# A change to a kernel

A Trainium2 kernel in raw Bass. Each change is traced through the code before it is run; then its result is given, and at the end why.

## The inputs

From the reference program:

~~~python
kernel_name = 'mk_adaln_d1_jaxref_r8_fc0b66'
~~~

The reference program's inputs, by name, type and shape:

~~~text
L0_attn_x: float32 [8, 1024, 128]
L0_attn_ln1_w: float32 [128]
L0_attn_ln1_b: float32 [128]
L0_attn_q_w: float32 [64, 128]
L0_attn_q_b: float32 [64]
L0_attn_k_w: float32 [64, 128]
L0_attn_k_b: float32 [64]
L0_attn_v_w: float32 [128, 128]
L0_attn_v_b: float32 [128]
L0_attn_o_w: float32 [128, 128]
L0_attn_o_b: float32 [128]
L0_attn_ln2_w: float32 [128]
L0_attn_ln2_b: float32 [128]
L0_attn_f1_w: float32 [512, 128]
L0_attn_f1_b: float32 [512]
L0_attn_f2_w: float32 [128, 512]
L0_attn_f2_b: float32 [128]
L0_ffn_gate_w: float32 [16, 128]
L0_ffn_gate_bias: float32 [16]
L0_ffn_w1: float32 [16, 64, 128]
L0_ffn_w2: float32 [16, 128, 64]
L0_ffn_w3: float32 [16, 64, 128]
L0_ffn_ws1: float32 [64, 128]
L0_ffn_ws2: float32 [128, 64]
L0_ffn_ws3: float32 [64, 128]
L0_c: float32 [8, 128]
L0_wmod: float32 [128, 768]
~~~

## The kernel

This version passes the check below. Parts that the changes do not touch are left out, as marked.

~~~python
from contextlib import ExitStack
import concourse.bass as bass
from concourse import mybir
F32 = mybir.dt.float32
F32R = mybir.dt.float32r
BF16 = mybir.dt.bfloat16
ALU = mybir.AluOpType
ACT = mybir.ActivationFunctionType
AX = mybir.AxisListType
P = 128
D = 128
F = 64
NSEQ = 8
STEPS = 8
TILES = 4
W = TILES * P
E = 16
NG = 4
UNITS = 8
ALLU = UNITS + 1
# ... lines 21 to 26 left out
MLP_SLOT = 6
LATE = 3
# ... lines 29 to 32 left out
ROW_SA, ROW_CA, ROW_GA = range(3)
def layer_kernel(nc, a):
    x_v = a["x"].rearrange("(q s t p) d -> q s p t d", q=2, s=STEPS, t=TILES)
    out_v = a["out"].rearrange("(q s t p) d -> q s p t d", q=2, s=STEPS, t=TILES)
    with ExitStack() as ctx:
        def sb(name, shape, dt=F32):
            return ctx.enter_context(nc.sbuf_tensor(name, shape, dt))
# ... lines 40 to 46 left out
        carry = sb("carry", [P, STEPS])
# ... lines 48 to 51 left out
        ob_row = sb("ob_row", [P, D])
# ... lines 53 to 57 left out
        modr = sb("modr", [P, 3, NSEQ, D])
# ... lines 59 to 61 left out
        vb_row = sb("vb_row", [P, D])
        f1bias = sb("f1bias", [P, FC])
        wqk = sb("wqk", [P, P])
        wv = sb("wv", [P, D])
# ... lines 66 to 68 left out
        w1_h = sb("w1_h", [P, ALLU, P], F32R)
        w1_l = sb("w1_l", [P, ALLU, P], F32R)
        w3_h = sb("w3_h", [P, UNITS, P], F32R)
        w3_l = sb("w3_l", [P, UNITS, P], F32R)
        w2 = sb("w2", [P, ALLU, P])
        xa = sb("xa", [P, 2, TILES, D])
        xb = sb("xb", [P, 2, TILES, D])
        u = sb("u", [P, 2, TILES, D])
        h = sb("h", [P, 2, TILES, D])
        hb = sb("hb", [P, 2, TILES, D])
        u1 = sb("u1", [P, 2, TILES, D])
        u1T = sb("u1T", [P, 2, W])
        rqk = sb("rqk", [P, 2, W])
        qT = sb("qT", [P, W])
        kT = sb("kT", [P, W])
        kt = sb("kt", [P, TILES, P])
        v1 = sb("v1", [P, 2, TILES, D + 1])
# ... lines 86 to 92 stand in the diff
        u2T_l = sb("u2T_l", [P, 2, W], F32R)
        gf = sb("gf", [P, GF, W])
        y2 = sb("y2", [P, 2, W])
        xg = sb("xg", [P, 2, TILES, D])
        X = sb("X", [P, 2, TILES, D])
        Xo = sb("Xo", [P, 2, TILES, D])
        h2T = sb("h2T", [P, 2, W])
        h2_h = sb("h2_h", [P, 2, W], F32R)
        h2_l = sb("h2_l", [P, 2, W], F32R)
# ... lines 102 to 122 left out
        gu = sb("gu", [P, LATE, W])
# ... lines 124 to 126 left out
        o = sb("o", [P, 2, TILES, D])
# ... lines 128 to 130 left out
        psA, psB, psC, psY = psAB[:, 0, :], psAB[:, 1, :], psCY[:, 0, :], psCY[:, 1, :]
        psR = ps("psR", [P, 2, W])
        psP = ps("psP", [P, 2, W])
        banks = [psA[:, :], psB[:, :], psC[:, :], psY[:, :], psR[:, 0, :], psR[:, 1, :], psP[:, 0, :], psP[:, 1, :]]
# ... lines 135 to 137 left out
            return (psAB if s == 0 and t % 2 else psP)[:, :, 0:P]
        def sums_of(s, t):
            return psCY if s == 0 and t % 2 else psR
# ... lines 141 to 147 stand in the diff
            return psP[:, q, :] if p else (psA, psB)[q][:, :]
        def qk_bank(p, q):
            return psP[:, q, :] if p > 1 else (psC[:, :], psY[:, :] if p else psR[:, 1, :])[q]
# ... lines 151 to 168 left out
        names = """u_ready h_ready hb_ready u1_ready u1T_ps u1T_ready qk_ps qk_relu qT_ready
            kT_ready v_ps v_ready kt_ps kt_ready sc_ps sc_ready num_ps den_ready rden_ready x1_ready state_sum
            state_ready u2_ready u2b_ready u2T_ps u2hi u2lo x1_gated xg_ready f1_ps gelu_done f2_ps y2_ready
            y2T_ps X_ready Xo_ready u3_ready u3b_ready u3T_ps h2_ready h2hi h2lo gate_ps tanh_done route comb_ready
            comb_ps w1_ps w3_ps silu_done gu_ready hid_ready w2_ps y_ready
            yT_ps out_ready""".split()
        S = {n: sem(n) for n in names}
        (u_ready, h_ready, hb_ready, u1_ready, u1T_ps, u1T_ready, qk_ps, qk_relu, qT_ready,
         kT_ready, v_ps, v_ready, kt_ps, kt_ready, sc_ps, sc_ready, num_ps, den_ready, rden_ready, x1_ready, state_sum,
         state_ready, u2_ready, u2b_ready, u2T_ps, u2hi, u2lo, x1_gated, xg_ready, f1_ps, gelu_done, f2_ps, y2_ready,
         y2T_ps, X_ready, Xo_ready, u3_ready, u3b_ready, u3T_ps, h2_ready, h2hi, h2lo, gate_ps, tanh_done, route, comb_ready,
         comb_ps, w1_ps, w3_ps, silu_done, gu_ready, hid_ready, w2_ps, y_ready,
# ... lines 181 to 188 left out
            iteration(STEPS - 1, None, None, None)
        row_order = sorted(range(NSEQ), key=lambda b: b % (NSEQ // 2))
        def seq(s, q):
# ... lines 192 to 210 stand in the diff
        raw_f1 = g
        raw_sh = hid
        raw_qk = wqk
# ... lines 214 to 221 left out
        SMALL = [(flat(wmod)[:, 0:6 * D], "wmod")]
        ATTN = [(vecs[:, :], "vecs"), (f1b[:, :], "f1b"), (raw_vw, "v_w"), (raw_owT, "o_wT"), (raw_qk[:, :], "qk_wT"), (ident[:, :], "ident"),
                (causal[:, :], "causal"), (carry[:, :], "carry"), (raw_f1[:, 0, :], "f1_wT"),
                (ob_row[:, :], "o_b_row"), (gb_row[:, :], "gate_b_row")]
        MOE = [(flat(raw_w1), "w1T"), (flat(raw_w3), "w3T"), (w2[:, 0:UNITS, :].rearrange("p a b -> p (a b)"), "w2T"),
               (raw_sh[:, 0, 0:P], "ws13T"), (w2[F:P, UNITS, :], "ws2T"), (f2[:, :, :].rearrange("p a b -> p (a b)"), "f2_wT"),
               (gate_w[:, :], "gate_wT"), (lower[:, :], "lower")]
        SPLITS = [(w[:, 0:UNITS, :].rearrange("p a b -> p (a b)"), l[:, 0:UNITS, :].rearrange("p a b -> p (a b)"), raw)
                  for w, l, raw in ((w1_h, w1_l, flat(raw_w1)), (w3_h, w3_l, flat(raw_w3)))]
        SPLITS += [(w1_h[:, UNITS, :], w1_l[:, UNITS, :], raw_sh[:, 0, 0:P])]
        block = ctx.enter_context(nc.Block())
        @block.sync
        def _(sp):
            def rows_of(view, q, s):
                return view[q, bass.ds(s, 1), :, :, :].rearrange("o p t d -> (o p) t d")
            def load_x(dst, loaded, s):
                for q in range(2):
                    sp.dma_start(dst[:, q, :, :], rows_of(x_v, q, s)).then_inc(loaded[q], 16)
            def get(places, done):
                for dst, name in places:
                    sp.dma_start(dst, a[name]).then_inc(done, 16)
            def spread(c, first, last):
                for i in range(first, last):
                    q, uu = i // UNITS, i % UNITS
                    if i >= RING:
                        sp.wait_ge(hid_ready, 2 * ALLU * c + position(c, 0, i - RING) + 1)
                    for k in range(2):
                        sp.dma_start(cbuf[F * k:F * k + F, i % RING, :],
                                     a["comb_rows"][2 * uu + k, q, :].partition_broadcast(F)).then_inc(cbuf_in[i % RING], 16)
            def comb_out(c):
                sp.wait_ge(combF_ready, c + 1)
                if c:
                    sp.wait_ge(hid_ready, 2 * ALLU * c - 1)
# ... lines 255 to 257 left out
            get([(cT[:, :], "cT")], cT_in)
            get(SMALL, small_in)
            load_x(xa, xa_in, 0)
            get(ATTN, attn_in)
            get(MOE, moe_in)
            sp.wait_ge(u_ready, 1)
            load_x(xa, xa_in, 1)
            def iteration(c, s, p, m):
# ... lines 266 to 273 left out
                if c is not None:
                    spread(c, 5, 2 * UNITS)
# ... lines 276 to 291 left out
        def _(pe):
            def product(out, w_h, w_l, x_h, x_l, start=True, stop=True):
                pe.matmul(out, w_h, x_h, start=start, stop=False)
                pe.matmul(out, w_l, x_h, start=False, stop=False)
                return pe.matmul(out, w_h, x_l, start=False, stop=stop)
# ... lines 297 to 299 left out
            for b in row_order:
                pe.matmul(banks[b][:, 0:3 * D], cspread[:, b // TILES, b % TILES, :], wm[:, 0:3 * D],
                          start=True, stop=True).then_inc(s_modr_ps, 1)
            pe.wait_ge(s_modr_cp, NSEQ - 2)
            for j in range(4):
                last = pe.matmul(psA[:, j * NSEQ:(j + 1) * NSEQ], wm[:, (2 + j) * D:(3 + j) * D], silu_c[:, :],
# ... lines 306 to 308 left out
            pe.matmul(psB[:, 0:D], raw_vw, raw_owT, start=True, stop=True)
            pe.matmul(psC[:, 0:1], raw_qk[:, :], vecs[:, LN1B:LN1B + 1], start=True, stop=True)
            for c in range(FC):
                last = pe.matmul(psC[:, 8 + c:9 + c], raw_f1[:, 0, c * P:(c + 1) * P], vecs[:, LN2B:LN2B + 1],
# ... lines 313 to 315 left out
            pe.matmul(psR[:, 0, 0:D], ln1b_sp, wvo, start=True, stop=False)
            pe.matmul(psR[:, 0, 0:D], vb_sp, raw_owT, start=False, stop=True).then_inc(s_vb_ps, 1)
# ... lines 318 to 326 left out
            def p_v(p, q):
                pe.wait_ge(u1T_ready, 2 * p + (q + 1 if p > 1 else 2))
                for t in range(TILES):
                    cols = slice(t * P, (t + 1) * P)
                    last = pe.matmul(v_bank(p, q)[:, cols], u1T[:, q, cols], wv[:, :], start=True, stop=True)
# ... lines 332 to 345 left out
            def a_scores(c, s, t):
# ... lines 347 to 352 left out
                elif s:
                    pe.wait_ge(sc_ready, TILES * s + t)
                elif t == 1:
# ... lines 356 to 358 left out
                cols = slice(t * P, (t + 1) * P)
                for q in range(2):
                    rows = slice(F * q, F * q + F)
                    last = pe.matmul(scores_of(s, t)[:, q, :], kT[rows, cols], qT[rows, cols], start=True, stop=True)
                last.then_inc(sc_ps, 1)
            def a_sums(s, t):
                nums, kv = nums_of(s, t), kv_of(s, t)
                if t == 0:
                    pe.wait_ge(v_ready, 2 * s + 2)
                    pe.wait_ge(state_ready, s + 1)
                    if not (isinstance(s, int) and s == 0):
                        pe.wait_ge(tanh_done, s)
                        pe.wait_ge(combF_ready, s)
                elif s:
# ... lines 373 to 381 stand in the diff
                    pe.matmul(nums[:, q, :], scT[:, t, q, :], v1[:, q, t, :], start=True, stop=False)
# ... lines 383 to 390 stand in the diff
                transposes(psR[:, q, :], un[:, q, :, :], u2T_ps)
            def a_f1(s, i):
                q, j = i // FC, i % FC
# ... lines 394 to 397 left out
                product((psA, psB)[i % 2][:, :], f1_h[:, j, :], f1_l[:, j, :], u2T_h[:, q, :],
                        u2T_l[:, q, :]).then_inc(f1_ps, 1)
            def a_f1_pair(c, s):
                pe.wait_ge(u2hi, 2 * s + 1)
                for j, bank in enumerate((psA, psB)):
# ... lines 403 to 409 stand in the diff
                for j, bank in enumerate((psA, psB)):
                    pe.matmul(bank[:, :], f1_h[:, j, :], u2T_l[:, 0, :], start=False, stop=True).then_inc(f1_ps, 1)
            def a_f2(s, i):
                q, j = i // FC, i % FC
                pe.wait_ge(gelu_done, 2 * FC * s + i + 1)
                pe.matmul(psR[:, q, :], f2[:, j, :], gf[:, i % GF, :], start=(j == 0), stop=(j == FC - 1)).then_inc(f2_ps, 1)
            def a_y2T(s, q):
                pe.wait_ge(y2_ready, 2 * s + q + 1)
                for t in range(TILES):
                    last = pe.transpose(psR[:, q, t * P:(t + 1) * P], y2[:, q, t * P:(t + 1) * P], ident[:, :])
                last.then_inc(y2T_ps, 1)
            def a_transpose3(s, q):
                pe.wait_ge(u3b_ready if q else u3_ready, s + 1)
                transposes(psR[:, q, :], un[:, q, :, :], u3T_ps)
            def a_gate(s):
                for k in range(8):
                    if k % TILES == 0:
                        pe.wait_ge(h2_ready, 2 * s + 1 + k // TILES)
                    last = pe.matmul(psR[:, 0, k * E:(k + 1) * E], h2T[:, k // TILES, (k % TILES) * P:(k % TILES + 1) * P],
                                     gate_w[:, :], start=True, stop=True)
                last.then_inc(gate_ps, 1)
            def a_comb(s):
                pe.wait_ge(comb_ready, s + 1)
                pe.transpose(psR[:, 0, 0:P], comb[:, :, :].rearrange("p e k -> p (e k)"), ident[:, :]).then_inc(comb_ps, 1)
            def c_up(c, n, s):
                q, uu = unit(c, n)
                if n % ALLU == 0:
# ... lines 437 to 461 stand in the diff
                if n == ALLU:
                    pe.wait_ge(y_ready, 2 * c + 1)
                if n == 0 and s is None:
                    pe.wait_ge(out_ready, 2 * c)
                rows = slice(0, P) if uu < UNITS else slice(F, P)
                pe.matmul(psY[:, :], w2[rows, uu, :], hid[rows, (2 * ALLU * c + n) % HIDS, :], start=(n % ALLU == 0),
                          stop=(n % ALLU == ALLU - 1)).then_inc(w2_ps, 1)
# ... lines 469 to 488 left out
            def iteration(c, s, p, m):
                for n in range(2 * ALLU + 2):
                    mlp = n == MLP_SLOT and s is not None
                    shared = unit(c, n)[1] == UNITS
                    if mlp:
# ... lines 494 to 496 left out
                        for i in range(2 * FC + 2):
                            if i == 0:
                                a_f1_pair(c, s)
                            elif 2 <= i < 2 * FC:
# ... lines 501 to 519 left out
                    if c is not None and 1 <= n < 2 * ALLU and not mlp:
# ... lines 521 to 549 left out
                    if p is not None and n == 2 * ALLU + 1:
# ... lines 551 to 571 left out
        def _(act):
            act.wait_ge(cT_in, 16)
            act.activation(silu_c[:, :], cT[:, :], ACT.Silu).then_inc(s_silu, 1)
            def normalise(dst, src, name, q):
                for t in range(TILES):
                    k = q * TILES + t
                    last = act.activation(dst[:, q, t, :], src[:, q, t, :], ACT.Identity, scale=rstd[name][:, k:k + 1],
# ... lines 579 to 582 left out
            def modulation_copies(first, last):
                for i in range(first, last):
                    b = row_order[i]
                    act.wait_ge(s_modr_ps, i + 1)
                    act.activation(modr[:, :, b, :], banks[b][:, 0:3 * D].rearrange("p (r d) -> p r d", r=3),
# ... lines 588 to 604 left out
            def p_kt(p):
                act.wait_ge(kt_ps, p + 1)
                act.activation(kt[:, :, :].rearrange("p t d -> p (t d)"), psP[:, 0, :], ACT.Copy).then_inc(kt_ready, 1)
# ... lines 608 to 613 left out
            def a_gelu(s, i):
# ... lines 615 to 617 left out
                act.activation(gf[:, i % GF, :], (psA, psB)[i % 2][:, :], ACT.Gelu,
                               bias=f1bias[:, i % FC:i % FC + 1]).then_inc(gelu_done, 1)
            def a_y2(s, q):
# ... lines 621 to 624 left out
                act.activation(y2[:, q, :], psR[:, q, :], ACT.Identity, scale=modc[:, GA, bass.ds(b, 1)],
                               bias=gaf2b[:, bass.ds(b, 1)]).then_inc(y2_ready, 1)
            def a_h2(s, q):
                act.wait_ge(u3T_ps, 2 * s + q + 1)
                b = seq(s, q)
                act.activation(h2T[:, q, :], psR[:, q, :], ACT.Identity, scale=modc[:, CB, bass.ds(b, 1)],
                               bias=modc[:, SB, bass.ds(b, 1)]).then_inc(h2_ready, 1)
            def a_h2hi(s, q):
                act.wait_ge(h2_ready, 2 * s + q + 1)
                act.activation(h2_h[:, q, :], h2T[:, q, :], ACT.Copy).then_inc(h2hi, 1)
            def a_tanh(s):
                act.wait_ge(gate_ps, s + 1)
                act.activation(th[:, :, :].rearrange("p k e -> p (k e)"), psR[:, 0, 0:8 * E], ACT.Tanh,
                               scale=0.5).then_inc(tanh_done, 1)
            def a_combF(s):
                act.wait_ge(comb_ps, s + 1)
                if s:
                    act.wait_ge(combD_in, 16 * s)
                act.activation(combF[:, :], psR[:, 0, 0:P], ACT.Copy).then_inc(combF_ready, 1)
# ... lines 644 to 657 stand in the diff
                               scale=modc[:, GB, bass.ds(seq(c, q), 1)]).then_inc(y_ready, 1)
            tables_of(ACT.Exp)
            modulation_copies(0, NSEQ)
# ... lines 661 to 672 left out
            def iteration(c, s, p, m):
                for n in range(2 * ALLU + 2):
                    if n == MLP_SLOT and s is not None:
# ... lines 676 to 682 left out
                    else:
                        if c is not None and n == ALLU + 2:
                            c_y(c, 0)
                        if c is not None and 1 <= n < 2 * ALLU:
# ... lines 687 to 713 left out
                    if c is not None and n == (2 if c == LAST else 1):
# ... lines 715 to 724 left out
        def _(pool):
# ... lines 726 to 729 left out
            def inv_std(name, s):
                pool.wait_ge(mv_done[name], s + 1)
                pool.tensor_tensor(ve[name][:, :], mv[name][:, :, 1], eps[:, :], ALU.add).then_inc(ve_done[name], 1)
                pool.tensor_tensor(negm[name][:, :], mv[name][:, :, 0], minus[:, :], ALU.mult).then_inc(negm_done[name], 1)
                pool.wait_ge(ve_done[name], s + 1)
                pool.tensor_tensor(rstd[name][:, :], ve[name][:, :], expo[:, :], ALU.pow).then_inc(rstd_done[name], 1)
                pool.wait_ge(negm_done[name], s + 1)
                pool.wait_ge(rstd_done[name], s + 1)
                pool.tensor_tensor(shift[name][:, :], negm[name][:, :], rstd[name][:, :], ALU.mult).then_inc(shift_done[name], 1)
            def modrow(r, s, q):
                row = modr[:, r, bass.ds(seq(s, q), 1), :]
                return row.to_broadcast([P, TILES, D])
            def p_hb(s, p, q):
                pool.wait_ge(h_ready, 2 * p + 2)
                if s is not None:
                    pool.wait_ge(x1_ready, TILES * s + TILES)
                pool.tensor_tensor(hb[:, q, :, :], h[:, q, :, :], wide(ob_row[:, :]), ALU.add).then_inc(hb_ready, 1)
            def a_gate_x1(s, q):
                pool.wait_ge(x1_ready, TILES * s + TILES)
                pool.tensor_tensor(xg[:, q, :, :], x1[:, q, :, :], modrow(ROW_GA, s, q), ALU.mult).then_inc(x1_gated, 1)
            def a_mix(s, q):
                pool.wait_ge(x1_gated, 2 * s + q + 1)
                pool.wait_ge(xb_in[q], 16 * s + 16)
                pool.tensor_tensor(xg[:, q, :, :], xg[:, q, :, :], xb[:, q, :, :], ALU.add).then_inc(xg_ready, 1)
            def a_h2lo(s, q):
                pool.wait_ge(h2hi, 2 * s + q + 1)
                pool.tensor_tensor(h2_l[:, q, :], h2T[:, q, :], h2_h[:, q, :].bitcast(F32), ALU.subtract).then_inc(h2lo, 1)
            inv_std("x", 0)
            inv_std("h", 0)
            pool.wait_ge(attn_in, 16 * len(ATTN))
            pool.wait_ge(u1_ready, 2)
            for q in range(2):
                p_hb(None, 0, q)
# ... lines 763 to 769 left out
            inv_std("x", 1)
            split_lo(1)
            def iteration(c, s, p, m):
                for n in range(2 * ALLU + 2):
                    if s is not None and n == 4:
                        inv_std("x1", s)
                    if s is not None and n == MLP_SLOT and c is not None:
                        pool.wait_ge(u2_ready, s + 1)
                    if p is not None and n == MLP_SLOT and c is not None:
                        p_hb(s, p, 0)
                        p_hb(s, p, 1)
                    if m is not None and n == MLP_SLOT and c is not None:
                        inv_std("x", m)
                        pool.wait_ge(h_ready, 2 * m + 2)
                    if s is not None and n == MLP_SLOT:
                        if c is None:
                            pool.wait_ge(u2_ready, 1)
# ... lines 787 to 792 stand in the diff
                            pool.wait_ge(s_modr, NSEQ // 2 + 1 + s // 2)
                        a_gate_x1(s, 0)
                        a_mix(s, 0)
# ... lines 796 to 811 stand in the diff
        def _(dve):
            link = [0]
            def chain(ins):
# ... lines 815 to 824 left out
            def normalise(dst, src, name, q):
                for t in range(TILES):
                    k = q * TILES + t
                    last = dve.tensor_scalar(dst[:, q, t, :], src[:, q, t, :], mv[name][:, k, 0:1],
                                             rstd[name][:, k:k + 1], ALU.subtract, ALU.mult)
                return last
            def m_stats(m, k):
                if k % TILES == 0:
                    dve.wait_ge(xa_in[k // TILES], 16 * m + 16)
# ... lines 834 to 842 stand in the diff
                                                        in1=modr[:, ROW_CA, seq(m, q), :], op0=ALU.subtract, op1=ALU.mult)
                    if m or q:
                        last.then_inc(u_ready, 1)
            def m_h(m, q):
                dve.wait_ge(rstd_done["x"], m + 1)
                if m:
                    dve.wait_ge(hb_ready, 2 * m)
                dve.wait_ge(u_ready, 2 * m + q if m else 1)
                for t in range(TILES):
                    k = q * TILES + t
                    last = dve.scalar_tensor_tensor(out=h[:, q, t, :], in0=u[:, q, t, :], scalar=rstd["x"][:, k:k + 1],
                                                    in1=modr[:, ROW_SA, seq(m, q), :], op0=ALU.mult, op1=ALU.add)
                last.then_inc(h_ready, 1)
            def p_stats(p, q):
                dve.wait_ge(h_ready, 2 * p + q + 1)
                for t in range(TILES):
                    last = bn("h", h[:, q, t, :], q * TILES + t)
                if q:
                    last.then_inc(st_done["h"], 1)
                    aggregate("h", p)
# ... lines 863 to 868 left out
            def p_v(p, q):
                dve.wait_ge(v_ps, 2 * p + q + 1)
                dve.tensor_tensor(v1[:, q, :, 0:D], v_bank(p, q).rearrange("p (t d) -> p t d", t=TILES),
                                  wide(vb_row[:, :]), ALU.add).then_inc(v_ready, 1)
            def p_elu_half(q, k):
                dve.wait_ge(qk_relu, q + 1)
                own, rows = slice(F * q, F * q + F), slice(F * k, F * k + F)
                dve.scalar_tensor_tensor(out=(qT, kT)[k][own, :], in0=eqk[q][rows, :], scalar=1.0, in1=rqk[rows, q, :],
                                         op0=ALU.min, op1=ALU.add).then_inc(kT_ready if k else qT_ready, 1)
            def p_elu(p, q):
# ... lines 879 to 881 left out
                own = slice(F * q, F * q + F)
                for k, dst in enumerate((qT, kT)):
                    rows = slice(F * k, F * k + F)
                    dve.scalar_tensor_tensor(out=dst[own, :], in0=eqk[q][rows, :], scalar=1.0, in1=rqk[rows, q, :],
                                             op0=ALU.min, op1=ALU.add).then_inc(kT_ready if k else qT_ready, 1)
# ... lines 887 to 892 stand in the diff
                if t == 0:
                    dve.wait_ge(hb_ready, 2 * s + 2)
                    dve.wait_ge(state_ready, s + 1)
# ... lines 896 to 903 stand in the diff
                dve.wait_ge(rden_ready, n)
                for q in range(2):
# ... lines 906 to 915 stand in the diff
                    last = bn("x1", x1[:, q, t, :], q * TILES + t)
                if t == TILES - 1:
                    last.then_inc(st_done["x1"], 1)
# ... lines 919 to 921 left out
            def a_u2hi(s, q):
                dve.wait_ge(u2T_ps, 2 * s + q + 1)
                dve.tensor_copy(u2T_h[:, q, :], psR[:, q, :]).then_inc(u2hi, 1)
            def a_u2lo(s, q):
                dve.wait_ge(u2hi, 2 * s + q + 1)
                dve.tensor_tensor(u2T_l[:, q, :], psR[:, q, :], u2T_h[:, q, :].bitcast(F32), ALU.subtract).then_inc(u2lo, 1)
            def a_X(s, q):
# ... lines 929 to 934 left out
                dve.tensor_tensor(X[:, q, :, :], psR[:, q, :].rearrange("p (t d) -> p t d", t=TILES), xg[:, q, :, :],
                                  ALU.add).then_inc(X_ready, 1)
# ... lines 937 to 945 left out
            def a_route(s, link):
# ... lines 947 to 958 left out
                if link == 0:
                    dve.tensor_scalar(score[:, :, :], th[:, :, :], 0.5, 0.5, ALU.mult, ALU.add)
                    last = dve.scalar_tensor_tensor(out=biased[:, :, :], in0=th[:, :, :], scalar=0.5, in1=wide(gb_row[:, :], 8),
                                                    op0=ALU.mult, op1=ALU.add)
                elif link == 1:
                    last = dve.tensor_reduce(gmax[:, :], biased[:, :, :].rearrange("p k (g e) -> p (k g) e", g=NG), AX.X, ALU.max)
                elif link == 2:
                    dve.tensor_tensor(gt[:, :, :, :], other, own, ALU.is_gt)
                    last = dve.tensor_tensor(ge[:, :, :, :], other, own, ALU.is_ge)
                elif link == 3:
                    last = dve.tensor_tensor(ge_f, ge_f, low, ALU.mult)
                elif link == 4:
                    last = dve.tensor_tensor(gt_f, gt_f, ge_f, ALU.max)
                elif link == 5:
                    last = dve.tensor_reduce(rank[:, :], gt[:, :, :, :].rearrange("p k g e -> p (k g) e"), AX.X, ALU.add)
                elif link == 6:
                    last = dve.tensor_scalar(penalty[:, :, :].rearrange("p k g -> p (k g)"), rank[:, :], 1.5, MASKED,
                                             ALU.is_ge, ALU.mult)
                elif link == 7:
                    pen = penalty[:, :, :].unsqueeze(3).to_broadcast([P, 8, NG, E // NG])
                    last = dve.tensor_tensor(cand[:, :, 0:E].rearrange("p k (g e) -> p k g e", g=NG),
                                             biased[:, :, :].rearrange("p k (g e) -> p k g e", g=NG), pen, ALU.add)
                elif link == 8:
                    for k in range(8):
                        last = dve.max(top[:, k, :], cand[:, k, 0:E])
                elif link == 9:
                    last = dve.memset(top[:, :, 4:8], SENTINEL)
                elif link == 10:
                    for k in range(8):
                        last = dve.match_replace(marked[:, k, :], top[:, k, :], cand[:, k, :], CHOSEN)
                else:
                    dve.scalar_tensor_tensor(out=comb[:, :, :].rearrange("p e k -> p k e"), in0=marked[:, :, 0:E], scalar=CHOSEN / 2,
                                             in1=score[:, :, :], op0=ALU.is_ge, op1=ALU.mult).then_inc(comb_ready, 1)
                    return
                last.then_inc(route, 1)
            def ring_wait(c, q, uu):
                i = UNITS * q + uu
                dve.wait_ge(cbuf_in[i % RING], 2 * 16 * (2 * c + i // RING + 1))
            def hid_of(c, n):
                g_n = 2 * ALLU * c + n
                if g_n >= HIDS:
                    dve.wait_ge(w2_ps, g_n - HIDS + 1)
                return hid[:, g_n % HIDS, :]
            def c_gu(c, n):
                q, uu = unit(c, n)
# ... lines 1004 to 1016 stand in the diff
            def c_hidden(c, n):
# ... lines 1018 to 1031 stand in the diff
                if isinstance(c, int) and c > 0:
                    dve.wait_ge(stored[q], 16 * c)
                dve.tensor_tensor(o[:, q, :, :], yT_of(q).rearrange("p (t d) -> p t d", t=TILES), Xo[:, q, :, :],
                                  ALU.add).then_inc(out_ready, 1)
            def sign_of(v, sign):
                chain(dve.tensor_scalar(sign, v, 0.0, 2.0, ALU.is_ge, ALU.mult))
                chain(dve.tensor_scalar(sign, sign, 1.0, None, ALU.subtract))
            def clamp(v, sign):
                chain(dve.tensor_tensor(v, v, sign, ALU.mult))
# ... lines 1041 to 1047 stand in the diff
            for k in range(8):
                m_stats(0, k)
            aggregate("x", 0)
            def modulation_rows(pair):
                dve.wait_ge(s_modr_cp, 2 * pair + 2)
                for b in row_order[2 * pair:2 * pair + 2]:
                    last = dve.tensor_scalar(modr[:, ROW_CA, b, :], modr[:, ROW_CA, b, :], 1.0, None, ALU.add)
# ... lines 1055 to 1057 left out
            m_u(0)
            for q in range(2):
                m_h(0, q)
            for q in range(2):
                p_stats(0, q)
            dve.wait_ge(attn_in, 16 * len(ATTN))
            dve.wait_ge(s_fold_ps, 1)
            chain(dve.tensor_copy(wvo, psB[:, 0:D]))
# ... lines 1066 to 1068 left out
            dve.tensor_tensor(bqk[:, :], psC[:, 0:1], vecs[:, QKB:QKB + 1], ALU.add)
            dve.tensor_tensor(f1bias[:, :], psC[:, 8:8 + FC], f1b[:, :], ALU.add)
            dve.tensor_copy(modc[:, :, :], psA[:, 0:4 * NSEQ].rearrange("p (j b) -> p j b", j=4))
            dve.tensor_scalar(wqk[:, :], wqk[:, :], vecs[:, LN1W:LN1W + 1], None, ALU.mult).then_inc(s_weights, 1)
# ... lines 1073 to 1077 left out
            chain(dve.tensor_copy(vb_row[:, :], psR[:, 0, 0:D]))
            dve.tensor_scalar(wv[:, :], wvo, vecs[:, LN1W:LN1W + 1], None, ALU.mult).then_inc(s_weights, 1)
            sign_rows = h2T[:, :, :].rearrange("p a (b d) -> p (a b) d", d=D)
            def gate_rows(r):
                rows, signs = modr[:, ROW_GA, r::NSEQ // 2, :], sign_rows[:, r::NSEQ // 2, :]
                sign_of(rows, signs)
                clamp(rows, signs).then_inc(s_modr, 1)
            gate_rows(0)
            dve.tensor_scalar(gb_row[:, :], gb_row[:, :], 0.5, None, ALU.add)
            chain(dve.tensor_scalar(modc[:, CB, :], modc[:, CB, :], 1.0, None, ALU.add))
# ... lines 1088 to 1090 left out
            dve.tensor_scalar(gaf2b[:, :], modc[:, GA, :], vecs[:, F2B:F2B + 1], None, ALU.mult)
# ... lines 1092 to 1103 left out
            def split_f1(part):
                hi, lo = f1_h[:, :, :].rearrange("p a b -> p (a b)"), f1_l[:, :, :].rearrange("p a b -> p (a b)")
                if part == 0:
                    chain(dve.tensor_scalar(raw_f1[:, 0, :], raw_f1[:, 0, :], vecs[:, LN2W:LN2W + 1], None, ALU.mult))
                elif part == 1:
# ... lines 1109 to 1112 left out
            def iteration(c, s, p, m):
                for n in range(2 * ALLU + 2):
                    if n == MLP_SLOT and s is not None:
                        if c is None:
                            for q in range(2):
                                m_h(p, q)
                            p_stats(p, 0)
                            p_stats(p, 1)
                        if m is not None:
# ... lines 1122 to 1125 left out
                            if c is not None:
                                aggregate("x", m)
                                m_u(m)
                        if c is not None and c % 2 == 0 and s < LAST:
                            gate_rows(c // 2 + 1)
# ... lines 1131 to 1143 stand in the diff
                        a_stats3(s, 1)
                    if s is not None and n == 9:
                        aggregate("X", s)
                    if s is not None and 1 <= n < TILES - 1 and c is not None:
                        a_mask(s, n + 1)
                    if links:
                        a_route(s, links.pop(0))
# ... lines 1151 to 1157 stand in the diff
                    if m is not None and n == MLP_SLOT and c is None:
                        aggregate("x", m)
                    if s is not None and n < TILES:
                        a_x1(s, n)
                        a_x1stats(s, n)
                        if n == TILES - 1:
                            aggregate("x1", s)
                        if n < TILES - 1 and c is None:
# ... lines 1166 to 1175 stand in the diff
                    if s is not None and n == 4:
                        a_norm2(s)
                    if s is not None and n == 5:
# ... lines 1179 to 1182 left out
                        a_stats3(s, 0)
                        a_X(s, 1)
                    if p is not None and n == 11 and c is not None:
# ... lines 1186 to 1192 stand in the diff
                        p_elu(p, 0)
# ... lines 1194 to 1214 stand in the diff
def kernel(**inputs):
    import numpy as np
    import concourse.bacc as bacc
    from concourse.bass_utils import run_bass_kernel_spmd
    def get(name):
        return np.asarray(inputs["L0_" + name])
    qT, kT = get("attn_q_w").T, get("attn_k_w").T
    vecs = [get("attn_ln1_w"), get("attn_ln1_b"), get("attn_ln2_w"), get("attn_ln2_b"),
            np.concatenate([get("attn_q_b"), get("attn_k_b")]), get("attn_v_b"), get("attn_f2_b")]
    chunks = lambda wT: wT.reshape(-1, P, wT.shape[1]).transpose(1, 0, 2).reshape(P, -1)
    w2 = get("ffn_w2").transpose(0, 2, 1).reshape(E * F, D)
    index = np.arange(P)
    group = np.arange(NG)
    arrays = {
        "x": get("attn_x").reshape(-1, D),
        "cT": get("c").T, "wmod": get("wmod"), "vecs": np.stack(vecs, axis=1),
        "f1b": get("attn_f1_b").reshape(FC, P).T,
        "v_w": get("attn_v_w"), "o_wT": get("attn_o_w").T,
        "qk_wT": np.concatenate([qT, kT], axis=1),
        "f1_wT": get("attn_f1_w").T, "f2_wT": chunks(get("attn_f2_w").T),
        "o_b": get("attn_o_b"), "gate_b": get("ffn_gate_bias"), "gate_wT": get("ffn_gate_w").T,
        "w1T": get("ffn_w1").reshape(E * F, D).T, "w3T": get("ffn_w3").reshape(E * F, D).T,
        "w2T": chunks(w2),
        "ws13T": np.concatenate([get("ffn_ws1").T, get("ffn_ws3").T], axis=1), "ws2T": get("ffn_ws2").T,
# ... lines 1239 to 1241 left out
        "carry": np.tile((np.arange(STEPS) % 2 == 0).astype(np.float32), (P, 1)),
# ... lines 1243 to 1254 left out
~~~

## The check

Each version is built for the chip and then run in the instruction-level simulator with its race detector on. The run must end, and the outputs must be finite and agree with the reference within bounds. A version can fail by a data race, a semaphore race, a deadlock, NaN or inf, wrong values, a read of memory that it has not written, or a refusal by the build. The simulator fills memory that was never written with NaN and refuses most reads of bytes that still belong to an earlier tile.

## Change 1, to the kernel above

~~~diff
--- before.py
+++ after.py
@@ -86,7 +86,7 @@
         scT = sb("scT", [P, TILES, 2, P])
         den = sb("den", [P, 2, 2])
         rden = sb("rden", [P, 2, 2])
-        state = sb("state", [P, D + 1])
+        state = sb("state", [P, 2, D + 1])
         x1 = sb("x1", [P, 2, TILES, D])
         un = sb("un", [P, 2, TILES, D])
         u2T_h = sb("u2T_h", [P, 2, W], F32R)
@@ -141,7 +141,7 @@
         def nums_of(s, t):
             return sums_of(s, t)[:, :, 0:D + 1]
         def kv_of(s, t):
-            return sums_of(s, t)[:, 0, D + 4:2 * D + 5]
+            return sums_of(s, t)[:, :, D + 4:2 * D + 5]
         def u1T_bank(p, q):
             return psP[:, q, :] if p else (psA, psB)[q][:, :]
         def v_bank(p, q):
@@ -192,19 +192,31 @@
             return s // 2 + NSEQ // 2 * q
         LAST = STEPS - 1
         def unit(c, n):
-            if c == LAST and n >= ALLU:
-                return 1, (n - ALLU - 1) % ALLU
+            if c == LAST:
+                return n // ALLU, (n % ALLU - 1) % ALLU
             return n // ALLU, n % ALLU
         def position(c, q, uu):
-            return uu if q == 0 else ALLU + uu + (c == LAST)
+            return ALLU * q + uu + (c == LAST)
+        def expert_ahead(c, n):
+            count = 2 * ALLU * c + n
+            while unit(*(divmod(count - 1, 2 * ALLU)))[1] == UNITS:
+                count -= 1
+            return count
+        def late(q, uu):
+            return q == 0 and uu < LATE
         def down_units(c, n):
             if c == LAST and n < MLP_SLOT:
-                return {4: (0, 1), 5: (2, 3)}.get(n, ())
+                return {2: (0,), 4: (1,), 5: (2, 3)}.get(n, ())
             if n < MLP_SLOT:
                 return {3: (0,), 4: (1, 2), 5: (3,)}.get(n, ())
+            if c != LAST and n <= MLP_SLOT + 1:
+                return (4, 5) if n == MLP_SLOT else ()
             return (n - 2,)
-        def shared_bank(c, q):
-            return psR[:, q, :] if c == LAST else psC[:, :]
+        def w3_bank(n):
+            return psC if n % 2 else psB
+        def freed(c, n):
+            count = 2 * ALLU * c + n - 1
+            return (gu_ready, LATE * c + unit(c, n - 2)[1] + 1) if n >= 2 and late(*unit(c, n - 2)) else (hid_ready, count)
         def wide(row, n=TILES):
             return row.unsqueeze(1).to_broadcast([P, n, row.shape[-1]])
         raw_w1, raw_w3 = X, Xo
@@ -373,9 +385,6 @@
                     pe.wait_ge(x1_ready, TILES * s + t)
                 elif t >= 2:
                     pe.wait_ge(x1_ready, t - 1)
-                for q in range(2):
-                    rows = slice(F * q, F * q + F)
-                    pe.matmul(kv[rows, :], kt[:, t, rows], v1[:, q, t, :], start=True, stop=True)
                 pe.wait_ge(sc_ready, TILES * s + t + 1)
                 cols = slice(t * P, (t + 1) * P)
                 for q in range(2):
@@ -383,8 +392,9 @@
                 if t:
                     pe.wait_ge(state_sum, TILES * s + t)
                 for q in range(2):
-                    rows = slice(F * q, F * q + F)
-                    last = pe.matmul(nums[:, q, :], qT[rows, cols], state[rows, :], start=False, stop=True)
+                    pe.matmul(nums[:, q, :], qT[:, cols], state[:, q, :], start=False, stop=True)
+                for q in range(2):
+                    last = pe.matmul(kv[:, q, :], kt[:, t, :], v1[:, q, t, :], start=True, stop=True)
                 last.then_inc(num_ps, 1)
             def a_transpose2(s, q):
                 pe.wait_ge(u2b_ready if q else u2_ready, s + 1)
@@ -403,7 +413,7 @@
                     if c is not None and j == 0:
                         pe.wait_ge(silu_done, 2 * ALLU * c + MLP_SLOT)
                     if c is not None and j == 1:
-                        pe.wait_ge(hid_ready, 2 * ALLU * c + MLP_SLOT)
+                        pe.wait_ge(hid_ready, 2 * ALLU * c + MLP_SLOT - 1)
                     pe.matmul(bank[:, :], f1_h[:, j, :], u2T_h[:, 0, :], start=True, stop=False)
                     pe.matmul(bank[:, :], f1_l[:, j, :], u2T_h[:, 0, :], start=False, stop=False)
                 pe.wait_ge(u2lo, 2 * s + 1)
@@ -437,25 +447,22 @@
                     pe.wait_ge(h2hi, 2 * c + q + 1)
                     pe.wait_ge(h2lo, 2 * c + q + 1)
                 if uu == UNITS:
-                    if c != LAST:
-                        pe.wait_ge(hid_ready, 2 * ALLU * c + n)
-                    product(shared_bank(c, q), w1_h[:, uu, :], w1_l[:, uu, :], h2_h[:, q, :], h2_l[:, q, :]).then_inc(w1_ps, 1)
+                    pe.wait_ge(*freed(c, n))
+                    product(w3_bank(n)[:, :], w1_h[:, uu, :], w1_l[:, uu, :], h2_h[:, q, :], h2_l[:, q, :]).then_inc(w1_ps, 1)
                     return
                 first = isinstance(c, int) and c == 0 and n == 0
                 if first:
                     pe.wait_ge(gelu_done, 2 * FC)
                 else:
-                    pe.wait_ge(silu_done, 2 * ALLU * c + n - (uu == 0) - (uu == 0 and n == ALLU + 1))
+                    pe.wait_ge(silu_done, expert_ahead(c, n))
                 if n == MLP_SLOT and s is not None:
                     pe.wait_ge(gelu_done, 2 * FC * s + 2 * FC - 1)
                 product(psA[:, :], w1_h[:, uu, :], w1_l[:, uu, :], h2_h[:, q, :], h2_l[:, q, :]).then_inc(w1_ps, 1)
-                if not first and q == 0 and 1 <= uu <= LATE:
-                    pe.wait_ge(gu_ready, LATE * c + uu)
-                elif not first:
-                    pe.wait_ge(hid_ready, 2 * ALLU * c + n - (uu == 0) - (uu == 0 and n == ALLU + 1))
+                if not first:
+                    pe.wait_ge(*freed(c, n))
                 if n == MLP_SLOT and s is not None:
                     pe.wait_ge(gelu_done, 2 * FC * s + 2 * FC)
-                product(psB[:, :], w3_h[:, uu, :], w3_l[:, uu, :], h2_h[:, q, :], h2_l[:, q, :]).then_inc(w3_ps, 1)
+                product(w3_bank(n)[:, :], w3_h[:, uu, :], w3_l[:, uu, :], h2_h[:, q, :], h2_l[:, q, :]).then_inc(w3_ps, 1)
             def c_down(c, n, s):
                 q, uu = unit(c, n)
                 pe.wait_ge(hid_ready, 2 * ALLU * c + n + 1)
@@ -644,14 +651,15 @@
             def c_silu(c, n):
                 q, uu = unit(c, n)
                 act.wait_ge(w1_ps, 2 * ALLU * c + n + 1)
-                if 2 <= n < LATE + 2:
-                    act.wait_ge(gu_ready, LATE * c + n - 1)
+                back = unit(c, n - 2) if n >= 2 else (1, UNITS)
+                if late(*back):
+                    act.wait_ge(gu_ready, LATE * c + back[1] + 1)
                 elif c or n >= 2:
                     act.wait_ge(hid_ready, 2 * ALLU * c + n - 1)
                 if uu < UNITS:
                     act.activation(g[:, n % 2, :], psA[:, :], ACT.Silu).then_inc(silu_done, 1)
                 else:
-                    act.activation(g[F:P, n % 2, :], shared_bank(c, q)[0:F, :], ACT.Silu).then_inc(silu_done, 1)
+                    act.activation(g[F:P, n % 2, :], w3_bank(n)[0:F, :], ACT.Silu).then_inc(silu_done, 1)
             def c_y(c, q):
                 act.wait_ge(w2_ps, 2 * ALLU * c + ALLU * q + ALLU)
                 act.activation(y[:, :], psY[:, :], ACT.Copy,
@@ -787,6 +795,8 @@
                             for k in range(2, len(SPLITS)):
                                 split_lo(k)
                             pool.wait_ge(s_wlo, len(SPLITS))
+                            p_hb(s, p, 0)
+                            p_hb(s, p, 1)
                             inv_std("h", 1)
                             pool.wait_ge(u1_ready, 4)
                         if s % 2 == 0:
@@ -796,16 +806,16 @@
                         a_gate_x1(s, 1)
                         a_mix(s, 1)
                         if c is None:
-                            p_hb(s, p, 0)
-                            p_hb(s, p, 1)
                             inv_std("x", m)
                     if s is not None and n == 9:
                         inv_std("X", s)
+                        if m is not None and c is not None:
+                            inv_std("h", m)
                     if s is not None and n == 16:
                         a_h2lo(s, 0)
                     if c is not None and n == (3 if c == LAST else 1):
                         a_h2lo(c, 1)
-                if m is not None:
+                if m is not None and c is None:
                     inv_std("h", m)
             iterations(iteration)
         @block.vector
@@ -834,9 +844,9 @@
                 last = bn("x", xa[:, k // TILES, k % TILES, :], k)
                 if k == 7:
                     last.then_inc(st_done["x"], 1)
-            def m_u(m, halves=(0, 1)):
+            def m_u(m):
                 dve.wait_ge(mv_done["x"], m + 1)
-                for q in halves:
+                for q in range(2):
                     for t in range(TILES):
                         k = q * TILES + t
                         last = dve.scalar_tensor_tensor(out=u[:, q, t, :], in0=xa[:, q, t, :], scalar=mv["x"][:, k, 0:1],
@@ -887,6 +897,11 @@
             def a_mask(s, t):
                 dve.wait_ge(sc_ps, TILES * s + t + 1)
                 dve.tensor_tensor(scT[:, t, :, :], scores_of(s, t), wide(causal[:, :], 2), ALU.mult).then_inc(sc_ready, 1)
+            def add_state(kv):
+                for q in range(2):
+                    rows = slice(F * q, F * q + F)
+                    last = dve.tensor_tensor(state[rows, q, :], state[rows, q, :], kv[rows, q, :], ALU.add)
+                return last
             def a_x1(s, t):
                 n = TILES * s + t + 1
                 nums, kv = nums_of(s, t), kv_of(s, t)
@@ -896,8 +911,6 @@
                 dve.wait_ge(num_ps, n)
                 if t:
                     dve.wait_ge(state_sum, n - 1)
-                if t < TILES - 1:
-                    dve.tensor_tensor(state[:, :], state[:, :], kv, ALU.add).then_inc(state_sum, 1)
                 dve.tensor_scalar(den[:, t % 2, :], nums[:, :, D], ATTN_EPS, None, ALU.add).then_inc(den_ready, 1)
                 dve.wait_ge(den_ready, n)
                 dve.reciprocal(rden[:, t % 2, :], den[:, t % 2, :]).then_inc(rden_ready, 1)
@@ -906,10 +919,12 @@
                     last = dve.scalar_tensor_tensor(out=x1[:, q, t, :], in0=nums[:, q, 0:D], scalar=rden[:, t % 2, q:q + 1],
                                                     in1=hb[:, q, t, :], op0=ALU.mult, op1=ALU.add)
                 last.then_inc(x1_ready, 1)
-                if t == TILES - 1:
-                    dve.tensor_tensor(state[:, :], state[:, :], kv, ALU.add).then_inc(state_sum, 1)
+                if t < TILES - 1:
+                    add_state(kv).then_inc(state_sum, 1)
+                else:
+                    add_state(kv).then_inc(state_sum, 1)
                     dve.wait_ge(state_sum, n)
-                    dve.tensor_scalar(state[:, :], state[:, :], carry[:, bass.ds(s, 1)], None, ALU.mult).then_inc(state_ready, 1)
+                    dve.tensor_scalar(state[:, :, :], state[:, :, :], carry[:, bass.ds(s, 1)], None, ALU.mult).then_inc(state_ready, 1)
             def a_x1stats(s, t):
                 dve.wait_ge(x1_ready, TILES * s + t + 1)
                 for q in range(2):
@@ -1004,13 +1019,13 @@
                 dve.wait_ge(silu_done, 2 * ALLU * c + n + 1)
                 if uu == UNITS:
                     dst = hid_of(c, n)
-                    dve.tensor_tensor(dst[F:P, :], shared_bank(c, q)[F:P, :], g[F:P, n % 2, :], ALU.mult).then_inc(hid_ready, 1)
+                    dve.tensor_tensor(dst[F:P, :], w3_bank(n)[F:P, :], g[F:P, n % 2, :], ALU.mult).then_inc(hid_ready, 1)
                     return
                 if 2 * ALLU * c + n >= LATE:
                     dve.wait_ge(hid_ready, 2 * ALLU * c + n - LATE + 1)
-                if n < LATE:
+                if late(q, uu):
                     dve.wait_ge(w3_ps, 2 * UNITS * c + uu + 1)
-                    dve.tensor_tensor(gu[:, n % LATE, :], psB[:, :], g[:, n % 2, :], ALU.mult).then_inc(gu_ready, 1)
+                    dve.tensor_tensor(gu[:, n % LATE, :], w3_bank(n)[:, :], g[:, n % 2, :], ALU.mult).then_inc(gu_ready, 1)
                 else:
                     ring_wait(c, q, uu)
                     dve.tensor_tensor(gu[:, n % LATE, :], g[:, n % 2, :], cbuf[:, (UNITS * q + uu) % RING, :], ALU.mult).then_inc(gc_ready, 1)
@@ -1018,14 +1033,14 @@
                 q, uu = unit(c, n)
                 if uu == UNITS:
                     return
-                if n < LATE:
-                    dve.wait_ge(gu_ready, LATE * c + n + 1)
+                if late(q, uu):
+                    dve.wait_ge(gu_ready, LATE * c + uu + 1)
                     ring_wait(c, q, uu)
                     dve.tensor_tensor(hid_of(c, n), gu[:, n % LATE, :], cbuf[:, uu, :], ALU.mult).then_inc(hid_ready, 1)
                     return
                 dve.wait_ge(gc_ready, (2 * UNITS - LATE) * c + UNITS * q + uu - LATE + 1)
                 dve.wait_ge(w3_ps, 2 * UNITS * c + UNITS * q + uu + 1)
-                dve.tensor_tensor(hid_of(c, n), psB[:, :], gu[:, n % LATE, :], ALU.mult).then_inc(hid_ready, 1)
+                dve.tensor_tensor(hid_of(c, n), w3_bank(n)[:, :], gu[:, n % LATE, :], ALU.mult).then_inc(hid_ready, 1)
             def c_out(c, q):
                 dve.wait_ge(yT_ps, 2 * c + q + 1)
                 dve.wait_ge(Xo_ready, 16 * c + 16)
@@ -1041,7 +1056,7 @@
                 return dve.scalar_tensor_tensor(out=v, in0=v, scalar=0.25, in1=sign, op0=ALU.max, op1=ALU.mult)
             dve.memset(v1[:, :, :, D:D + 1], 1.0)
             dve.memset(cand[:, :, E:E + 4], SENTINEL)
-            dve.memset(state[:, :], 0.0).then_inc(state_ready, 1)
+            dve.memset(state[:, :, :], 0.0).then_inc(state_ready, 1)
             dve.wait_ge(s_silu, 1)
             dve.tensor_copy(flat(cspread).rearrange("p (b m) -> p b m", b=NSEQ),
                             silu_c[:, :].unsqueeze(2).to_broadcast([P, NSEQ, P])).then_inc(s_cb, 1)
@@ -1131,13 +1146,15 @@
                         if c is not None and m is not None:
                             m_h(m, 0)
                             m_h(m, 1)
+                            p_stats(m, 0)
+                            p_stats(m, 1)
                     links = list(range(*route_slots.get(n, (0, 0)))) if s is not None else []
                     if n == 2 * ALLU - 1:
                         while len(links) > 1:
                             a_route(s, links.pop(0))
-                    if c is not None and n == LATE:
-                        c_hidden(c, 1)
-                        c_hidden(c, 2)
+                    if c is not None and n == (LATE if c != LAST else LATE + 1):
+                        c_hidden(c, n - 2)
+                        c_hidden(c, n - 1)
                     if c is not None and 1 <= n < 2 * ALLU:
                         c_gu(c, n)
                     if s is not None and n == 8:
@@ -1151,7 +1168,7 @@
                     if s is not None and n == 5:
                         a_u2hi(s, 0)
                         a_u2lo(s, 0)
-                    if c is not None and LATE <= n < 2 * ALLU:
+                    if c is not None and (LATE if c != LAST else LATE + 1) <= n < 2 * ALLU:
                         c_hidden(c, n)
                     for link in links:
                         a_route(s, link)
@@ -1166,10 +1183,8 @@
                             split_f1(n)
                         if n == TILES - 1 and c is None:
                             m_u(p)
-                    if c is not None and n == LATE - 1:
-                        c_hidden(c, 0)
-                    if c is None and n == MLP_SLOT:
-                        m_u(m, (0,))
+                    if c is not None and n == (LATE - 1 if c != LAST else LATE):
+                        c_hidden(c, n - LATE + 1)
                     if p is not None and n == 4 and c is not None:
                         p_v(p, 0)
                         p_v(p, 1)
@@ -1186,7 +1201,7 @@
                         p_elu(p, 0)
                         p_elu(p, 1)
                     if c is None and n == 9:
-                        m_u(m, (1,))
+                        m_u(m)
                     if s is not None and n == 10:
                         a_norm3(s)
                     if c is None and n == 11:
@@ -1194,21 +1209,19 @@
                         p_elu(p, 1)
                         p_v(p, 0)
                         p_v(p, 1)
+                        m_h(m, 1)
                     if c is not None and n == 12:
                         c_out(c, 0)
-                    if c is None and n == 17:
-                        m_h(m, 0)
-                        m_h(m, 1)
-                    if m is not None and n == 17:
-                        p_stats(m, 0)
                     if p is not None and n == 18:
                         a_mask(p, 0)
                     if s is not None and n == 18:
                         c_gu(s, 0)
-                    if m is not None and n == 18:
-                        p_stats(m, 1)
                 if p is not None:
                     a_mask(p, 1)
+                if m is not None and c is None:
+                    m_h(m, 1)
+                    p_stats(m, 0)
+                    p_stats(m, 1)
                 if c is not None:
                     c_out(c, 1)
             iterations(iteration)
~~~

### Trace

1. Hunks in order.
- `state` grows to [P, 2, D+1]. `kv_of` spans both banks of the pair, columns 132 to 260.
- `unit`, `position` and `down_units` put the shared unit first in each half of the last step. `expert_ahead`, `late`, `w3_bank` and `freed` are new; w3 products alternate psB and psC.
- `a_sums`: kv matmuls follow the nums matmuls and use full rows.
- `a_f1_pair`: the psB wait falls by one.
- `c_up`, `c_silu`, `c_gu`, `c_hidden`: new bank and counts.
- Pool: at c None, `p_hb` moves before `inv_std("h", 1)`. In steady state `inv_std("h", m)` moves to n == 9.
- `m_u` loses `halves`. `add_state` is new and in `a_x1` stands after `x1_ready`.
- DVE iteration: in steady state `p_stats(m, ...)` moves to MLP_SLOT. At c None, `m_u(m)` is whole at n == 9, `m_h(m, 1)` is at n == 11, and `m_h(m, 1)`, `p_stats(m, 0)`, `p_stats(m, 1)` stand at the end.

2. State shape. kv[:, q, :] is kt[:, t, :] against v1[:, q, t, :], 128 partitions by 129 columns, ending at column 261 of 512, so it stays in one bank. `add_state` adds only rows 64q to 64q+63 of plane q; the memset zeroes both planes. The full-row product qT with state[:, q, :] therefore meets zeros in the other half's rows, and the result equals the old half-row matmul. The carry multiply keeps those zeros. The nums group closes before kv's `start=True`, and the Trainium skill's PSUM page says that flag clears bits, not data, so nums survive.

3. Does kv of tile t survive until it is read? PE for t+1 writes kv only after `pe.wait_ge(state_sum, TILES * s + t)`, which follows add_state of tile t-1 in this numbering. The bytes are safe. The bank is less clear: for s ≥ 1 every tile uses psR, and the first nums matmul waits only on `x1_ready` and `sc_ready`. `add_state` now comes after `x1_ready`, and `a_mask(s, t+1)` precedes `a_x1(s, t)`. PE may write columns 0 to 128 of psR while DVE reads columns 132 to 260. The PSUM page treats that overlap as a bank collision. The printed lines show no wait between them; whether the overlap occurs depends on timing and on left-out PE lines. This stays open as a possible B.

4. w3 banks. For c = 0, n = 0 uses psB, n = 1 psC, n = 2 psB. `freed(0, 2)`: n-2 = 0 is late, so `gu_ready` ≥ 1, the reader of psB at n = 0. `freed(0, 5)`: unit 3 is not late, so `hid_ready` ≥ 4, which counts n = 3 on psC. `freed(1, 0)`: `hid_ready` ≥ 17, which covers n = 16 on psB. The f1 wait of 18c + 5 covers n = 4, the last psB user before MLP_SLOT. Each count meets its reader.

5. psA. `expert_ahead(1, 0)`: count 18, previous unit is (1, 8), shared, so 17; silu of n = 16, psA's last reader, is required. `expert_ahead(0, 9)`: count 9, unit(0, 8) is shared, giving 8, the silu of n = 7. Both name the right reader.

6. Last step. unit(7, 0) = (0, 8), unit(7, 1) = (0, 0), unit(7, 9) = (1, 8), unit(7, 10) = (1, 0); position gives 1 for expert 0 and 10 for (1, 0). `c_gu(7, 0)` makes the first hid increment. `c_hidden(7, 1)` comes at n = 3, 2 and 3 at n = 4, then 4. `c_gu(7, 4)` reuses gu slot 1 and waits `hid_ready` ≥ 126 + 2 = 128, which `c_hidden(7, 1)` at n = 3 supplied. The downs go 0, 1, (2, 3), then 4 at n = 6, with none missed.

7. Downs before the last step: n = 6 yields (4, 5), n = 7 none, n = 8 yields 6. The sequence is whole. How n = 6 is called lies in left-out lines.

8. Pool moves. At c None, `hb_ready` ≥ 4 no longer implies `u1_ready` ≥ 4. Can `m_h(2, ·)` overwrite h while u1 of step 1 still reads it? `m_h` also waits `dve.wait_ge(rstd_done["x"], m + 1)` = 3, and Pool issues `inv_std("x", m)` after `pool.wait_ge(u1_ready, 4)`. That wait orders the old readers of h. In steady state `inv_std("h", m)` at n == 9 waits `mv_done["h"]`, fed by `p_stats(m, 1)` at MLP_SLOT; no cycle appears.

9. `m_h` at c None. Here s = 0, p = 1, m = 2. Loads of u: `m_u(2)` at n == 9 fills both halves and raises `u_ready` to 5. At n == 11 `m_h(2, 1)` waits `u_ready` ≥ 5, writes h[:, 1, :, :] and raises `h_ready` to 5. At the end `m_h(2, 1)` runs again, rewrites the same half from the same inputs, and raises `h_ready` to 6.

10. Who writes h[:, 0, :, :] for step 2? The removed block held `m_h(m, 0)` beside `m_h(m, 1)`. In the new text the only `m_h(m, 0)` stands under `if c is not None and m is not None`, which is false here. The `m_h(p, q)` loop at MLP_SLOT writes p = 1. A left-out call is unlikely: unchanged lines were there before too, and a second call would have added an `h_ready` count to the old total of two. Half 0 therefore keeps step 1's h.

11. Does anything hang or trap? `p_stats(2, 0)` waits `h_ready` ≥ 5 and `p_stats(2, 1)` waits 6; both are met. The next iteration's `p_hb` waits 2p+2 = 6, also met. The bytes were written, so no NaN or unwritten read arises. The stale half is finite: its statistics, u1, q, k, v and hb for sequence half q = 0 at step 2 are those of step 1. The output at step 2 of those sequences is built on the wrong rows, far outside any rounding bound. The repeated write of h[:, 1] brings the same values, DVE's own `route` waits stand between the two, and no reader takes that half between them.

12. Weighing. The stale h half occurs on every schedule and the counts hide it, so the run would end with finite but wrong rows. The psR overlap of step 3 is possible and would surface as B before the comparison if the detector meets it, but it hangs on timing and unseen lines. The forecast is wrong values, from `m_h(m, 1)` issued twice where half 0 is needed.

Verdict before the run: it gives wrong values (chance of passing: 3 in 100).

### Result

The version failed with a data race.

~~~text
PsumBankConflict: PSUM bank conflict (core 0): PE WRITE(psR) and the earlier DVE READ(psR) both use PSUM bank 4, partitions 0-31, and nothing orders them: the earlier instruction is DVE instruction #314 and engine PE is only synchronized with DVE instructions through #313.
Prior Instruction I-5446 : DVE TensorTensor out=[dt.float32@state_set:[[258, 64], [1, 129]]] in=[dt.float32@state_set:[[258, 64], [1, 129]], dt.float32@psR_set+132:[[1024, 64], [1, 129]]] op=AluOpType.add 
Current Instruction I-809 :  PE Matmult wait:S[sc_ready]>=6 out=[dt.float32@psR_set:[[1024, 128], [1, 129]]] in=[dt.float32@v1_set+129:[[1032, 128], [1, 129]], dt.float32@scT_set+256:[[1024, 128], [1, 128]]] start_tensor_calc=True stop_tensor_calc=False tile_size=(128, 128) tile_position=(0, 0) 
~~~

## Trying a fix

Step 3 found it: DVE #314 is `add_state` reading psR+132, q = 0, of s = 1, t = 0; PE, ordered only through #313, starts t = 1 (`sc_ready` 6 = 4 + 1 + 1) in bank 4. `x1_ready` must follow `add_state`. Step 10's missing `m_h(m, 0)` is mended too.

~~~diff
--- before.py
+++ after.py
@@ -912,4 +912,6 @@
                 if t:
                     dve.wait_ge(state_sum, n - 1)
+                if t < TILES - 1:
+                    add_state(kv).then_inc(state_sum, 1)
                 dve.tensor_scalar(den[:, t % 2, :], nums[:, :, D], ATTN_EPS, None, ALU.add).then_inc(den_ready, 1)
                 dve.wait_ge(den_ready, n)
@@ -920,7 +922,5 @@
                                                     in1=hb[:, q, t, :], op0=ALU.mult, op1=ALU.add)
                 last.then_inc(x1_ready, 1)
-                if t < TILES - 1:
-                    add_state(kv).then_inc(state_sum, 1)
-                else:
+                if t == TILES - 1:
                     add_state(kv).then_inc(state_sum, 1)
                     dve.wait_ge(state_sum, n)
@@ -1210,5 +1210,5 @@
                         p_v(p, 0)
                         p_v(p, 1)
-                        m_h(m, 1)
+                        m_h(m, 0)
                     if c is not None and n == 12:
                         c_out(c, 0)
~~~

For tiles 0 to 2 both reads of kv now precede `x1_ready` on DVE, so PE's wait covers them; tile 3 keeps its old order, and `state_sum` still rises once per tile. `m_h(2, 0)` at n == 11 waits `u_ready` 4, which `m_u(2)` supplies, and `h_ready` still gains two. The remaining risk is a bank conflict after tile 3, whose sum now also reads psY, or another hidden fault in left-out lines. Chance of passing: 82 in 100.

The patched version passed the check.

The run confirms all three hunks together, not on a chip; none was tested alone, so the `m_h(m, 0)` hunk is not proven. The patch cures the race by putting the add of tiles 0 to 2 back in its old place; the rest of the change stays. "`x1_ready` must follow `add_state`" is too strong: tile 3 keeps the reverse. `state_ready` covers the next step's sums; `a_transpose2`, which writes psR sooner, waits on `u2_ready`, and the line that raises it, presumably in `a_norm2` after the add, is left out. Tile 3's sum "now also reads psY" only for s = 0.

## Why change 1 failed

Two engines may use one PSUM bank in the same quadrant only in turn: before the second access a wait must cover the first, for example a wait on an increment that the first access, or a later compute instruction of its engine, carries. The old place of the add, ahead of `den`, gave that; the last tile's add, already late, was covered for the next step's sums by `state_ready`. A run on a chip could fail too: the Trainium skill's PSUM page measures TensorE write against VectorE read in one bank and quadrant as an error with wrong data, even on disjoint columns; overlap is timing.

The trace in hindsight. Step 3 found the real pair, then left it open as hanging "on timing and on left-out PE lines". The check reports any pair that nothing orders, whatever the timing, and only a wait elsewhere in PE's left-out lines could have ordered this one. Putting s = 1, t = 1 into the waits (`x1_ready` 5, `sc_ready` 6, `state_sum` only afterwards) leaves no printed wait that covers the add, so the race should have been forecast.

Step 3 also slipped an index: PE for tile t + 1 waits `state_sum` ≥ `TILES * s + t + 1`, which follows the add of tile t, and only so are the bytes safe. At s = 0 the race is absent: before tile 2 returns to tile 0's psR, PE has waited `state_sum` ≥ 1 inside tile 1.

Step 12 ranked wrongly: the race stops the run before outputs are compared. The second fault, `m_h(m, 1)` issued twice with half 0 never filled for step 2, likely gives wrong values; no run showed it, since the race came first. The patched version has `m_h(m, 0)` in the earlier place.

To carry over. When a PSUM read is moved past the increment that the next writer of its bank waits on, put real numbers into every wait before that writer's first matmul in the same quadrant, disjoint columns included. An unordered pair is a failure of this check, not a matter of timing.
